# A change to a kernel

A Trainium2 kernel in raw Bass. Each change is traced through the code before it is run; then its result is given, and at the end why.

## The inputs

From the reference program:

~~~python
kernel_name = 'mk_cond_resid_d4_seqx_r8_e43b29'
~~~

The reference program's inputs, by name, type and shape:

~~~text
x: float32 [64, 32, 512]
itok_B_0_15: int32 [64]
itok_B_0_7: int32 [64]
itok_Bx16_0_63: int32 [64, 16]
itok_B_207_1644: int32 [64]
L0_cond_weights: float32 [16, 32, 32]
L1_cond_W: float32 [512, 512]
L1_cond_Wr: float32 [8, 512]
L1_cond_A: float32 [8, 16, 512]
L1_cond_B: float32 [8, 512, 16]
L2_cond_weights: float32 [16, 32, 32]
L3_cond_Wq: float32 [4096, 512]
L3_cond_Wk: float32 [1024, 512]
L3_cond_Wv: float32 [1024, 512]
L3_cond_Wo: float32 [512, 4096]
L3_cond_q_norm_w: float32 [128]
L3_cond_k_norm_w: float32 [128]
L3_cond_k_cache: float32 [64, 32, 8, 128]
L3_cond_v_cache: float32 [64, 32, 8, 128]
~~~

## The kernel

This version passes the check below. Parts that the changes do not touch are left out, as marked.

~~~python
from contextlib import ExitStack
import concourse.bass as bass
from concourse import mybir
from concourse.alu_op_type import AluOpType as ALU
F32, F16, BF16 = mybir.dt.float32, mybir.dt.float16, mybir.dt.bfloat16
I32, U32 = mybir.dt.int32, mybir.dt.uint32
ACT = mybir.ActivationFunctionType
AX = mybir.AxisListType
SP = mybir.EngineType.SP
RMAX = bass.bass_isa.ReduceOp.max
ds = bass.ds
P = 128
B, S, D = 64, 32, 512
BT = P // S
NT = B // BT
# ... lines 16 to 18 left out
ER = E * R
ROUTE = E + ER
HD, HQ, HK = 128, 32, 8
REP = HQ // HK
PAGES, PS, NPP = 64, 32, 16
L = PS * NPP
LK = L + S
LC = L // P
# ... lines 27 to 32 stand in the diff
HALF = HD // 2
HALVES = ROT * HB
PG = HK * 2 * PS
EPS = 1e-6
SCALE = float(HD) ** -0.5
# ... lines 38 to 48 left out
WC = 1024
# ... lines 50 to 52 left out
def after(eng, sem, value):
    if not isinstance(value, int) or value > 0:
        eng.wait_ge(sem, value)
# ... lines 56 to 60 left out
    step(v.tensor_scalar(out=pow2[:, cols].bitcast(I32), in0=mag[:, cols].bitcast(I32), scalar1=EXPONENT,
                         scalar2=None, op0=ALU.bitwise_and))
    step(v.reciprocal(up[:, cols], pow2[:, cols]))
    step(v.tensor_scalar(out=up[:, cols], in0=up[:, cols], scalar1=TOP, scalar2=None, op0=ALU.mult))
    step(v.tensor_scalar(out=down[:, cols], in0=pow2[:, cols], scalar1=1.0 / TOP, scalar2=None, op0=ALU.mult))
# ... lines 66 to 72 stand in the diff
    if n == 1:
        return v.tensor_scalar(out=c[:, 0:1], in0=c[:, 0:1], scalar1=TINY, scalar2=None, op0=ALU.max)
    if n == 2:
        return v.tensor_scalar(out=c[:, 1:2].bitcast(I32), in0=c[:, 0:1].bitcast(I32), scalar1=EXPONENT,
# ... lines 77 to 88 left out
NO = 4
def store_buffers(ot1):
    lent = ot1[:, :, :, :].rearrange("p a h c -> p (a h c)")
    return ([lent[:, i * 2 * D:(i + 1) * 2 * D].bitcast(F16) for i in range(NO)],
            lent[:, NO * 2 * D:NO * 2 * D + 3 * NKV].rearrange("p (a m) -> p a m", a=3))
def store_new_keys(sp, t, j, src, kn_d, stored):
    w = PG // KB
    dst = kn_d[ds(t * BT, BT), :, j * w:(j + 1) * w].rearrange("b p c -> p b c")
    sp.dma_start(dst, src.rearrange("p (b c) -> p b c", b=BT)).then_inc(stored, 16)
def store_new_values(sp, t, vp, vn_d, stored):
    for r, part in enumerate((0, 1, 2, 0)):
        sp.dma_start(vn_d[r, ds(t * P, P), :], vp[:, part, :]).then_inc(stored, 16)
def load_row_scales(sp, b, row_scale, rs_d, loaded):
    for h in range(HB):
        sp.dma_start(row_scale[h * S:(h + 1) * S, :], rs_d[ds(b * S, S), h * HK:(h + 1) * HK]).then_inc(loaded, 16)
# ... lines 104 to 111 stand in the diff
        page_row[0:1, ds(b * NPP + half * (NPP // 2), NPP // 2)], engines=(SP,), min_val=0,
        max_val=PAGES - 1, skip_runtime_bounds_check_because="page numbers are below PAGES")[1]
# ... lines 114 to 122 stand in the diff
            load_page(sp, half * (NPP // 2) + j, page, keys, k_d, loaded)
def load_fresh(sp, b, fresh, vn_d, loaded):
    for r in range(BT):
        sp.dma_start(fresh[r * S:(r + 1) * S, :, :].rearrange("p h c -> p (h c)"),
                     vn_d[r, ds(b * S, S), :]).then_inc(loaded, 16)
def conditional_residual(nc, x, per_row, lens, pages, mixers, lin_t, route_t, b_t, w_t, wo_t, q_norm, k_norm,
                         k_t, v_rows, inv_freq, out):
    x_v = x.rearrange("(t b) s d -> t (b s) d", b=BT)
    out_v = out.rearrange("(t b) s d -> t (b s) d", b=BT)
    x3_d = nc.dram_tensor("x3_scratch", (NT, P, D), F32).ap()
    k_d = nc.dram_tensor("k_parts", (PAGES, P, PG), F16).ap()
    v_d = nc.dram_tensor("v_parts", (PAGES * PS, HK * 2 * HD), F16).ap()
# ... lines 135 to 141 stand in the diff
    with whole:
        def keep(name, shape, dt):
            return whole.enter_context(nc.sbuf_tensor(name, shape, dt))
        ident = keep("ident", [P, P], F32)
        ident16 = keep("ident16", [P, P], F16)
# ... lines 147 to 152 left out
        oscale = keep("oscale", [P, 1], F32)
        v_idx = keep("v_idx", [P, B * LC], I32)
        lens_f = keep("lens_f", [P, B], F32)
        iota = keep("iota", [P, L], F16)
        w = keep("w", [P, WN, KD, 2, WC], F16)
        ROOM = (NPP + 1) * HK * 2 * PS + HK * 2 * P + EV * HK * 2 * HD + HK * HD + 4 * NPP
        room = keep("room", [P, ROOM], F16)
        rscale = [keep(f"rscale{i}", [P, HK], F32) for i in range(2)]
# ... lines 161 to 190 left out
        values1 += [take([HK, 2, HD], F16) for _ in range(LC - EV)]
        values0 += [take([HK, 2, HD], F16) for _ in range(LC - EV)]
        wo_here = columns[:, half:2 * half].rearrange("p (h two d) -> p h two d", two=2, d=D)
        samples = ((keys0, keys1), (query0, query1), (values0, values1), (fresh0, fresh1), rscale, page0)
        ot1 = keep("ot1", [P, 2, HQ, P], BF16)
        inv = [keep(f"inv{i}", [P, HALVES], F32) for i in range(2)]
        out_q = [whole.enter_context(nc.semaphore(f"stored_heads{i}")) for i in range(4)]
        v_out, rs_out = (whole.enter_context(nc.semaphore(s)) for s in ("stored_values", "stored_scales"))
        stores = (out_q, v_out, rs_out)
        early, early_values = (whole.enter_context(nc.semaphore(s)) for s in ("early_samples", "early_values"))
        ab = ExitStack()
        with ab:
            def mid(name, shape, dt):
                return ab.enter_context(nc.sbuf_tensor(name, shape, dt))
# ... lines 205 to 212 left out
            xcol = [mid(f"xcol{i}", [P, 12], F32) for i in range(2)]
            xh = mid("xh", [P, D], F16)
            xl = mid("xl", [P, D], F16)
            xt0 = mid("xt0", [P, KD, 2, P], F16)
# ... lines 217 to 224 stand in the diff
    with ctx:
        def sb(name, shape, dt):
            return ctx.enter_context(nc.sbuf_tensor("mix_" + name, shape, dt))
        def sem(name):
            return ctx.enter_context(nc.semaphore("mix_" + name))
        NSRC = 8
# ... lines 231 to 234 left out
        blocks = sb("blocks", [P, BT, S], F32)
# ... lines 236 to 239 left out
        low = sb("low", [ER, D], F32)
        lent = ot1[:, :, :, :].rearrange("p a h c -> p (a h c)").bitcast(F32)
# ... lines 242 to 263 left out
        turns = ring[1][:, 0:NT * HALF].rearrange("p (t c) -> p t c", t=NT)
# ... lines 265 to 280 left out
        ps = [ctx.enter_context(nc.psum_tensor(f"mix_ps{j}", [P, D], F32)) for j in range(TI)]
# ... lines 282 to 293 left out
        margin, shares, routed, gated, h_turned, hg_t, experts, two, last_mix, three = (sem(s) for s in (
# ... lines 295 to 313 left out
        PARTS = ((0, 0, 0), (0, 0, 2), (3, 4, 3), (3, 4, 1))
# ... lines 315 to 318 left out
        def _(sp):
            def load_scan(q):
                src = sources[q // NSRC][q % NSRC]
                sp.dma_start(ring[q % 2][:, :].rearrange("p (n m) -> p n m", m=src.shape[2]), src
                             ).then_inc(ring_in[q % 2], 16)
            def store(g):
                for j in range(TI):
                    sp.wait_ge(three, g * TI + j + 1)
                    sp.dma_start(x3_d[g * TI + j], xc[j][:, :]).then_inc(stored, 16)
# ... lines 328 to 335 left out
            sp.dma_start(lens_i[:, :], lens.rearrange("(o b) -> o b", o=1).to_broadcast([P, B])).then_inc(inputs, 16)
# ... lines 337 to 341 left out
            sp.dma_start(low[:, :], b_t).then_inc(kept, 16)
# ... lines 343 to 350 left out
            for g in range(NG):
# ... lines 352 to 370 left out
                if g == 2:
                    sp.wait_ge(stored, TI * 16)
                    for i in range(2):
                        sp.dma_start(x3[i][:, :], x3_d[i]).then_inc(x3_in, 16)
# ... lines 375 to 420 left out
        def _(pool):
# ... lines 422 to 432 left out
            nc.gpsimd.tensor_copy(ident16[:, :], ident[:, :]).then_inc(made, 1)
# ... lines 434 to 489 left out
        def _(pe):
# ... lines 491 to 497 left out
            def turn_local(n, bank, cols):
                pe.wait_ge(local, n + 1)
                nc.tensor.transpose(bank[0:2, 0:P], pow2[:, cols], ident[:, :]).then_inc(rows, 1)
            def turn_input():
# ... lines 502 to 504 left out
                for k in range(KD):
                    for h, part in enumerate((xh, xl)):
                        at = (2 * k + h) * P
                        last = nc.tensor.transpose(both_parts[:, at:at + P], part[:, k * P:(k + 1) * P], ident16[:, :])
                last.then_inc(x_turned, 1)
# ... lines 510 to 514 left out
            for g in range(NG):
                t = g * TI
                for j in range(TI):
                    pe.wait_ge(one, t + j + 1)
                    for k in range(KD):
                        last = nc.tensor.transpose(ps[j][:, k * P:(k + 1) * P], xb[j][:, k * P:(k + 1) * P],
                                                   ident[:, :])
                    last.then_inc(turned, 1)
                if g == 0:
                    pe.wait_ge(kept, 3 * 16)
                for j in range(TI):
                    pe.wait_ge(one_t, t + j + 1)
                    for k in range(KD):
                        last = mm(ps[j][:, 0:ROUTE], x1t[j][:, k * P:(k + 1) * P], route[:, k, :], start=(k == 0),
                                  stop=(k == KD - 1))
                    last.then_inc(routed, 1)
# ... lines 531 to 534 left out
                for j in range(TI):
                    pe.wait_ge(gated, t + j + 1)
                    nc.tensor.transpose(ps[j][:, 0:P], hg[j][:, :], ident[:, :]).then_inc(h_turned, 1)
                for j in range(TI):
                    pe.wait_ge(hg_t, t + j + 1)
                    mm(base[j][:, :], hgt[j][:, :], low[:, :], start=False, stop=True).then_inc(experts, 1)
# ... lines 541 to 544 left out
                for j in range(TI):
# ... lines 546 to 548 left out
                    pe.wait_ge(two, t + j + 1)
# ... lines 550 to 553 left out
        def _(dve):
# ... lines 555 to 631 left out
            for t in range(NT):
                last = v.tensor_scalar(out=bias[:, t, :], in0=iota8[:, :], scalar1=small[:, 2, t:t + 1],
                                       scalar2=LANG_BIAS, op0=ALU.is_equal, op1=ALU.mult)
            step(last)
            for g in range(NG):
# ... lines 637 to 715 left out
                for j in range(TI):
                    dve.wait_ge(experts, t + j + 1)
                    after(dve, stored, TI * 16 * g)
                    v.tensor_tensor(xc[j][:, :], base[j][:, :], xb[j][:, :], ALU.add).then_inc(two, 1)
# ... lines 720 to 724 left out
            dve.wait_ge(x_turned, 1)
            step(v.tensor_copy(xt[:, :, :, :].rearrange("p k h c -> p (k h c)"), ps[0][:, :].bitcast(F16)))
            x3_of(NG - 1, range(2))
            spread_to(1, ps[1], slice(0, 2))
# ... lines 729 to 735 stand in the diff
            return ctx.enter_context(nc.sbuf_tensor("proj_" + name, shape, dt))
        def sem(name):
            return ctx.enter_context(nc.semaphore("proj_" + name))
        NB, NR = 4, 4
        LATE = 3
        xt = [xt0, sb("xt1", [P, KD, 2, P], F16)]
        square = [sb(f"square{i}", [P, HB, HD], BF16) for i in range(2)]
# ... lines 743 to 747 left out
        rn = [sb(f"rn{i}", [P, D], F32) for i in range(NR)]
        kr, v32 = xc[0:KB], xc[KB:KB + VB]
        lent = ot1[:, :, :, :].rearrange("p a h c -> p (a h c)")
        turned, vp = store_buffers(ot1)
        blk = [ctx.enter_context(nc.psum_tensor(f"proj_blk{i}", [P, D], F32)) for i in range(NB)]
        tq = [ctx.enter_context(nc.psum_tensor(f"proj_tq{i}", [P, D], F32)) for i in range(2)]
# ... lines 754 to 758 left out
        tab_done, sum_done, kn_done, tq_done, high, low = (sem(s) for s in (
            "tables", "rotated", "keys_normalised", "heads_turned", "heads_high", "heads_low"))
        out_q, v_out, rs_out = stores
# ... lines 762 to 766 left out
        keys, query, values, fresh, rscale, page0 = samples
# ... lines 768 to 782 left out
        scale_chain, wo_row, wo_most, iota_int, iota_done = (sem(s) for s in (
            "scale_chain", "wo_row", "wo_most", "iota_int", "iota"))
        pages_in = sem("pages_in")
        craw = [sb(f"chunk{i}", [P, SC], F32) for i in range(3)]
        cparts = [sb(f"chunk_parts{i}", [P, 2 * SC], F16) for i in range(2)] + [
            lent[:, NO * 2 * D + 3 * NKV:NO * 2 * D + 3 * NKV + 2 * SC].bitcast(F16)]
        c_in = [sem(f"chunk_in{i}") for i in range(3)]
        c_out = [sem(f"chunk_stored{i}") for i in range(3)]
        c_high, c_low = sem("chunk_high"), sem("chunk_low")
        def store_of(t, n):
            count, at = divmod(t * ROT + n, NO)
# ... lines 794 to 799 stand in the diff
                return src, dst[:, :, 0], dst[:, :, 1]
            src = tq[n % 2][:, :].rearrange("p (h b s) -> p b h s", h=HB, b=BT)
            dst = buf[:, :].rearrange("p (b h two s) -> p b h two s", b=BT, two=2, h=HB)
            return src, dst[:, :, :, 0], dst[:, :, :, 1]
# ... lines 804 to 810 left out
        key_c = (k_t.rearrange("(c n) p m -> c p n m", n=2 * halves),
                 k_d.rearrange("(c n) p m -> c p n m", n=2 * halves))
        value_c = (v_rows.rearrange("(c p) (n m) -> c p n m", p=P, m=SC),
                   v_d.rearrange("(c p) (n m) -> c p n m", p=P, m=2 * SC))
        out_c = (wo_t.rearrange("(c n p) m -> c p n m", p=P, n=2),
                 wo_d.rearrange("p (c n) h m -> c p n (h m)", n=2))
        CHUNKS_ALL = NT * CHUNKS
        PARTS = CHUNKS_ALL // 3
# ... lines 819 to 826 left out
        def chunk(i, m):
            kind, at = divmod(m, PARTS)
            n = halves if kind == 0 else 1
            at, half = divmod(at, 2)
            return (key_c, value_c, out_c)[kind][i][ds(at, 1), :, half * n:(half + 1) * n].rearrange(
# ... lines 832 to 839 left out
        def heads_at(t, step):
            if step < 0:
                return None if is_tile(t, 0) else heads_at(t - 1, step + BLK)
            at = step - LATE
# ... lines 844 to 849 stand in the diff
            return None if is_tile(t, 0) else (t - 1, n + BLK - NB)
        @block.sync
        def _(sp):
            def store_heads(t, n):
                idx = t * ROT + n
                sp.wait_ge(high, idx + 1)
# ... lines 856 to 862 stand in the diff
                    store_new_keys(sp, t, n - QB, src, kn_d, out_q[at])
            def store_values(t):
                sp.wait_ge(vmid, (t + 1) * VB)
                sp.wait_ge(vlow, (t + 1) * VB)
                store_new_values(sp, t, vp, vn_d, v_out)
            def store_scales(t, p):
                sp.wait_ge(inv_done, t + 1)
                sp.dma_start(rs_d[ds(t * P, P), :], inv[p][:, 0:HQ]).then_inc(rs_out, 16)
            def load_chunk(m):
                src = chunk(0, m)
                sp.dma_start(craw[m % 3][:, :].rearrange("p (n m) -> p n m", n=src.shape[1]), src
                             ).then_inc(c_in[m % 3], 16)
            def store_chunk(m):
                dst = chunk(1, m)
                sp.wait_ge(c_low, m + 1)
                sp.dma_start(dst, cparts[m % 3][:, :].rearrange("p (n m) -> p n m", n=dst.shape[1])
# ... lines 879 to 896 left out
            sp.dma_start(page0, pages[0:2, :].rearrange("(o b) j -> o (b j)", o=1)).then_inc(pages_in, 16)
            def first_sample():
                for i in range(NO):
                    sp.wait_ge(out_q[i], 16 * -(-ROT // NO))
                sp.wait_ge(v_out, 16 * 4)
                sp.wait_ge(rs_out, 16)
                sp.wait_ge(pages_in, 16)
                sp.wait_ge(wo_scaled, 1)
                sp.wait_ge(iota_done, 2)
# ... lines 906 to 912 stand in the diff
                    early_pages[:] = pages_of(nc, 0, half, page0)
                if half < 2:
                    for j in (at, at + 1):
                        load_page(sp, half * (NPP // 2) + j, early_pages[j], keys[0], k_d, early)
                if n == 8:
                    load_fresh(sp, 0, fresh[0], vn_d, early)
                if n in (9, 10):
                    load_row_scales(sp, n - 9, rscale[n - 9], rs_d, early)
            early_pages = []
            def second_sample(n):
                if n == 2:
                    sp.wait_ge(early, SAMPLE + 16 * HB)
                sp.wait_ge(blk_done, (NT - 1) * BLK + n // 2 * 2)
                half, at = divmod((n - 2) * 2, NPP // 2)
                if at == 0 and half < 2:
                    early_pages[:] = pages_of(nc, 1, half, page0)
                if half < 2:
# ... lines 930 to 936 stand in the diff
                    load_fresh(sp, 1, fresh[1], vn_d, early)
            def body(t, p):
                for n in range(BLK):
                    if chunk_at(t, n) is not None:
# ... lines 941 to 945 left out
                    if heads_at(t, n - 2):
                        store_heads(*heads_at(t, n - 2))
                    if n == 7 and not is_tile(t, 0):
                        store_values(t - 1)
                    if n == 4 and not is_tile(t, NT - 2) and not is_tile(t, NT - 1):
# ... lines 951 to 954 left out
                        sp.dma_start(x3[p][:, :], x3_d[ds(t + 2, 1)].rearrange("o p d -> (o p) d")
# ... lines 956 to 971 left out
            store_heads(NT - 1, QB - 1)
# ... lines 973 to 975 left out
        def _(pe):
            mm = nc.tensor.matmul
            def turn_heads(t, n):
                idx = t * ROT + n
                if n < QB:
                    pe.wait_ge(sum_done, idx + 1)
                    src = rn[n % NR]
# ... lines 983 to 990 stand in the diff
                last.then_inc(tq_done, 1)
            def bank_free(t, n):
                if n < ROT:
                    pe.wait_ge(rot_done, t * ROT + n + 1)
                else:
                    pe.wait_ge(v_read, t * VB + n - ROT + 1)
            def body(t, p):
                after(pe, xturned, 2 * 16 * t)
                for n in range(BLK):
# ... lines 1000 to 1004 left out
                    chunk, at = divmod(n * D, WC)
                    for k in range(KD):
                        wh, wl = (w[:, chunk, k, h, at:at + D] for h in range(2))
                        mm(out, xt[p][:, k, 0, :], wh, start=(k == 0), stop=False)
# ... lines 1009 to 1015 stand in the diff
                    nc.tensor.transpose(wo_ps[0:1, 0:P], pow2[:, 2:3], ident[:, :]).then_inc(wo_row, 1)
                if t == WO_TILES + 1:
                    pe.wait_ge(iota_done, 2)
                    pe.wait_ge(wo_most, 1)
                    mm(wo_ps[:, P:P + 1], ones[0:1], most_wo[0:1], start=True, stop=True).then_inc(wo_reduced, 1)
            tiles(pe, body)
            for n in range(QB, ROT):
                turn_heads(NT - 1, n)
        @block.scalar
        def _(act):
            copy = lambda out, in_, **kw: nc.scalar.activation(out, in_, ACT.Copy, **kw)
            def x_high(t, p):
                act.wait_ge(scaled, t)
                after(act, xturned, 2 * 16 * (t - 1))
# ... lines 1030 to 1036 stand in the diff
                copy(dst, src).then_inc(high, 1)
            def squares(t, n):
                after(act, sq_done, t * ROT + n - 1)
                for h in range(HB):
                    at = h * QB + n if n < QB else HQ + (n - QB) * HB + h
                    last = nc.scalar.activation(square[n % 2][:, h, :], blk[n % NB][:, h * HD:(h + 1) * HD], ACT.Square,
                                                accum_out=ss[:, 0, at:at + 1])
                last.then_inc(sq_done, 1)
            def normalise_keys(t, p, j):
                act.wait_ge(sum_done, t * ROT + QB + j + 1)
                act.wait_ge(inv_done, t + 1)
                for h in range(HB):
                    cols = slice(h * HD, (h + 1) * HD)
                    at = HQ + j * HB + h
                    last = copy(kr[j][:, cols], kr[j][:, cols], scale=inv[p][:, at:at + 1])
                last.then_inc(kn_done, 1)
# ... lines 1053 to 1069 left out
            def body(t, p):
                for n in range(BLK):
# ... lines 1072 to 1096 left out
                    if n >= ROT:
                        j = n - ROT
# ... lines 1099 to 1107 left out
            heads_high(NT - 1, QB)
            middle(NT - 1, 1)
            heads_high(NT - 1, QB + 1)
        @block.gpsimd
        def _(pool):
            g = nc.gpsimd
            def tables(t, p):
                after(pool, rot_done, (t - 1) * ROT)
                for i in range(2):
                    for tab, trig, w in ((ta, cos, wa), (tb, sin, wb)):
                        last = g.tensor_tensor(tab[p][:, i, :].rearrange("p (h c) -> p h c", h=2),
                                               trig[:, ds(t, 1), :].to_broadcast([P, 2, HALF]),
                                               w[:, i, :].rearrange("p (h c) -> p h c", h=2), ALU.mult)
                last.then_inc(tab_done, 1)
            def add(t, n):
# ... lines 1123 to 1137 stand in the diff
                g.tensor_tensor(v32[j][:, :], v32[j][:, :], vp[:, 0, j * D:(j + 1) * D], ALU.subtract
                                ).then_inc(rest1, 1)
            def rest_low(t, j):
                pool.wait_ge(vmid, t * VB + j + 1)
                g.tensor_tensor(vp[:, 2, j * D:(j + 1) * D], v32[j][:, :], vp[:, 1, j * D:(j + 1) * D],
                                ALU.subtract).then_inc(vlow, 1)
            def first_values():
                for i in range(3):
                    pool.wait_ge(c_out[i], 16 * SPLIT)
                for c in range(EV):
                    g.indirect_dma_start(out=values[0][c][:, :, :].rearrange("p h two d -> p (h two d)"), out_offset=None,
                                         in_=v_d, in_offset=bass.IndirectOffsetOnAxis(v_idx[:, c:c + 1].bitcast(U32), 0)
                                         ).then_inc(early_values, 16)
            def later_values(c):
                if c == LC:
                    pool.wait_ge(early_values, 16 * EV)
# ... lines 1154 to 1156 left out
                g.indirect_dma_start(out=values[c // LC][c % LC][:, :, :].rearrange("p h two d -> p (h two d)"),
                                     out_offset=None, in_=v_d,
                                     in_offset=bass.IndirectOffsetOnAxis(v_idx[:, c:c + 1].bitcast(U32), 0)
                                     ).then_inc(early_values, 16)
            def body(t, p):
                for n in range(ROT):
# ... lines 1163 to 1182 left out
            g.iota(iota_i, pattern=[[1, L]], base=0, channel_multiplier=0).then_inc(iota_int, 1)
            pool.wait_ge(iota_int, 1)
            g.tensor_copy(iota[:, :], iota_i).then_inc(iota_done, 1)
# ... lines 1186 to 1191 left out
        def _(dve):
# ... lines 1193 to 1204 left out
            def mean(t, p):
                dve.wait_ge(sq_done, (t + 1) * ROT)
# ... lines 1207 to 1228 left out
            def rotate(t, p, n):
                idx = t * ROT + n
                if n == 0:
                    dve.wait_ge(tab_done, t + 1)
                dve.wait_ge(sq_done, idx + 1)
                after(dve, sum_done, idx - 1)
                src = blk[n % NB][:, :].rearrange("p (h c) -> p h c", h=HB)
                cos_w = ta[p][:, n // QB, :].unsqueeze(1).to_broadcast([P, HB, HD])
                v.tensor_tensor(ra[n % 2][:, :].rearrange("p (h c) -> p h c", h=HB), src, cos_w, ALU.mult)
                src = blk[n % NB][:, :].rearrange("p (h two c) -> p h two c", h=HB, two=2)[:, :, ::-1, :]
# ... lines 1239 to 1242 left out
            def heads_low(t, n):
                dve.wait_ge(high, t * ROT + n + 1)
                src, hi, lo = head_views(t, n)
                v.tensor_tensor(lo, src, hi, ALU.subtract).then_inc(low, 1)
# ... lines 1247 to 1261 left out
            def body(t, p):
# ... lines 1263 to 1286 left out
                if t == WO_TILES + 1:
# ... lines 1288 to 1290 left out
                    v.tensor_tensor(oscale[:, :], down[:, 1:2], down[:, 2:3], ALU.mult).then_inc(wo_scaled, 1)
# ... lines 1292 to 1307 left out
            dve.wait_ge(vlow, (NT - 1) * VB)
            j, bank, scale = VB - 1, blk[(BLK - 1) % NB], col[(NT - 1) % 2][:, 6:7]
            for to in (v32[j][:, :], vp[:, 0, j * D:(j + 1) * D]):
                last = v.tensor_scalar(out=to, in0=bank[:, :], scalar1=scale, scalar2=None, op0=ALU.mult)
# ... lines 1312 to 1318 stand in the diff
    START = 1
    ctx = ExitStack()
    with ctx:
        def sb(name, shape, dt):
            return ctx.enter_context(nc.sbuf_tensor("att_" + name, shape, dt))
        def sem(name):
            return ctx.enter_context(nc.semaphore("att_" + name))
        keys, query, values, fresh, rscale, page0 = samples
        norm = [sb(f"norm{i}", [P, LK], F32) for i in range(2)]
        WOH = 4
        HERE = wo_here.shape[1]
        wo_rest = sb("wo", [P, HQ - HERE, 2, D], F16)
        page_row = sb("page_row", [1, B * NPP], I32)
        idx = [sb(f"idx{i}", [P, LC], U32) for i in range(2)]
        mask = [sb(f"mask{i}", [P, S + L + S], F32) for i in range(2)]
        prob = [sb(f"prob{i}", [P, LK], F32) for i in range(2)]
        col = [sb(f"col{i}", [P, 4], F32) for i in range(2)]
        parts = [sb(f"parts{i}", [P, BT, S], F16) for i in range(2)]
        tph = [sb(f"tph{i}", [P, L + P], F16) for i in range(2)]
        tpl = [sb(f"tpl{i}", [P, L], F16) for i in range(2)]
        ot = [sb("ot0", [P, 2, HQ, P], BF16), ot1]
# ... lines 1340 to 1343 left out
        tr = [ctx.enter_context(nc.psum_tensor(f"att_tr{i}", [P, D], F32)) for i in range(2)]
        tr_new = ctx.enter_context(nc.psum_tensor("att_tr_new", [P, P], F16))
        o_ps = ctx.enter_context(nc.psum_tensor("att_o", [P, D], F32))
        y_ps = ctx.enter_context(nc.psum_tensor("att_y", [P, D], F32))
        wo_in, unmasked = [sem(f"wo_in{i}") for i in range(2)], sem("unmasked")
        kq_in = [sem(f"keys_in{i}") for i in range(2)]
# ... lines 1350 to 1354 left out
        idx_done, idx_seen, qk_seen = sem("idx"), sem("idx_seen"), sem("scores_seen")
# ... lines 1356 to 1369 left out
        def quad_views(quad, k, p):
            bi, half = divmod(k, HK // QUAD)
            heads = slice(half * QUAD * REP, (half + 1) * QUAD * REP)
            src = quad[:, :].rearrange("p (h s) -> p h s", s=S)
            return src, [ot[p][:, a, heads, bi * S:(bi + 1) * S] for a in range(2)]
        WO_BEHIND = {0: (0, 1, 2, 3, 4, 5), 4: (6,), 5: (7,)}
        def wo_of(first, last):
            return wo_here[:, first:last] if last <= HERE else wo_rest[:, first - HERE:last - HERE]
        out_q, v_out, rs_out = stores
# ... lines 1379 to 1384 left out
        def cached(q):
            return (slice(0, L), slice(L, LK)) if q == 0 else (slice(S, LK), slice(0, S))
        def row_scale(i):
            bi, h = divmod(i, HK)
            return rscale[bi % 2][:, h:h + 1]
# ... lines 1390 to 1394 left out
        def _(sp):
            def load(t, bi):
                p = bi % 2
                b = t * BT + bi
                if b == 2:
                    for heads in out_q:
                        sp.wait_ge(heads, 16 * (NT * ROT // len(out_q)))
                    sp.wait_ge(v_out, 16 * NT * 4)
# ... lines 1403 to 1409 stand in the diff
                if c >= 2:
                    sp.wait_ge(wo_in[c % 2], 16 * (c // 2))
                heads = (c * WOH, (c + 1) * WOH)
                sp.dma_start(wo_of(*heads), wo_d[:, heads[0]:heads[1], :, :]).then_inc(wo_in[c % 2], 16)
            def result(t, p):
                sp.wait_ge(res_done, t + 1)
                sp.dma_start(out_v[ds(t, 1)].rearrange("o p d -> (o p) d"), res[p][:, :]).then_inc(stored[p], 16)
            def body(t, p, past):
                for bi in range(BT):
                    if past or bi > 1:
                        load(t, bi)
                    for c in WO_BEHIND.get(t * BT + bi, ()):
                        load_wo(c)
                    if bi == 1 and past == 2:
                        result(t - 2, p)
                after(sp, stored[p], 8 * t - 8 * p)
                sp.dma_start(res[p][:, :], x3_d[ds(t, 1)].rearrange("o p d -> (o p) d")).then_inc(x_in[p], 16)
            turned, vp = store_buffers(ot1)
            for j in range(KB):
                at = ((NT - 1) * ROT + QB + j) % NO
                store_new_keys(sp, NT - 1, j, turned[at], kn_d, out_q[at])
            store_new_values(sp, NT - 1, vp, vn_d, v_out)
            sp.dma_start(page_row[:, :], pages.rearrange("(o b) j -> o (b j)", o=1)).then_inc(pages_in, 16)
# ... lines 1433 to 1439 left out
        def _(pool):
            g = nc.gpsimd
            def gather(b, p, c):
                if c == 0:
                    after(pool, pv_done, (b - 1) * HK)
                    g.tensor_copy(idx[p][:, :], v_idx[:, ds(b * LC, LC)]).then_inc(idx_done, 1)
# ... lines 1446 to 1458 left out
            def out_low(t, k, p):
                pool.wait_ge(o_kept, t * (U // QUAD) + k + 1)
                src, dst = quad_views(of, k, p)
                g.tensor_tensor(dst[1], src, dst[0], ALU.subtract).then_inc(ol_done, 1)
            def body(t, p, past):
                for i in range(U):
# ... lines 1465 to 1468 left out
                    bi, c = i // HK + 1, i % HK - (HK - LC)
                    if c >= 0 and (bi < BT or t < NT - 1) and t * BT + bi > 1:
                        gather(t * BT + bi, bi % 2, c)
# ... lines 1472 to 1478 left out
        def _(pe):
            mm = nc.tensor.matmul
            def scores(t, i):
                bi, h = divmod(i, HK)
                p, q = bi % 2, i % 2
                n = t * U + i
# ... lines 1485 to 1491 stand in the diff
                nh, nl = keys[p][:, NPP, h, 0, :], keys[p][:, NPP, h, 1, :]
                old, new = (sc[q][:, part] for part in cached(q))
                old = old.rearrange("p (n s) -> p n s", s=PS)
                for a, k, kn, start, stop in ((qh, kh, nh, True, False), (qh, kl, nl, False, False),
                                              (ql, kh, nh, False, True)):
                    mm(old, a, k, start=start, stop=stop)
                    last = mm(new, a, kn, start=start, stop=stop)
                last.then_inc(qk_done, 1)
            def turn(n, q):
# ... lines 1501 to 1503 left out
                for c in range(LC):
                    last = nc.tensor.transpose(tr[q][:, c * P:(c + 1) * P], old[:, c * P:(c + 1) * P], ident[:, :])
                last.then_inc(tr_done, 1)
            def turn_new(n, q):
                pe.wait_ge(new_done, n + 1)
                after(pe, tn_done, n)
                nc.tensor.transpose(tr_new[:, :], parts[q][:, :, :].rearrange("p a s -> p (a s)"), ident16[:, :]
                                    ).then_inc(trn_done, 1)
            def weigh(t, i):
                bi, h = divmod(i, HK)
                p, q = bi % 2, i % 2
                n = t * U + i
                if isinstance(n, int) and n == 0:
                    pe.wait_ge(early_values, 16 * 2 * LC)
# ... lines 1518 to 1532 left out
            def project(t, p, h):
# ... lines 1534 to 1539 left out
                for a, w, start, stop in ((0, 0, True, False), (0, 1, False, False), (1, 0, False, True)):
                    last = mm(y_ps[:, :], ot[p][:, a, h, :], wo_of(h, h + 1)[:, 0, w, :], start=(h == 0 and start),
                              stop=(h == HQ - 1 and stop))
                if h == HQ - 1:
                    last.then_inc(y_done, 1)
# ... lines 1545 to 1565 left out
        def _(act):
            copy = lambda out, in_, **kw: nc.scalar.activation(out, in_, ACT.Copy, **kw)
            def exps(n, i, q):
                act.wait_ge(nb_done, n + 1)
                nc.scalar.activation(prob[q][:, :], prob[q][:, :], ACT.Exp, bias=col[q][:, 1:2],
                                     scale=row_scale(i), accum_out=col[q][:, 2:3]).then_inc(exp_done, 1)
            def high(n, q):
# ... lines 1573 to 1579 left out
            def keep_out(t, k, p):
# ... lines 1581 to 1584 left out
                src, dst = quad_views(o_ps, k, p)
# ... lines 1586 to 1604 left out
        def _(dve):
# ... lines 1606 to 1612 left out
            def maximum(t, i):
                bi, h = divmod(i, HK)
                q = i % 2
                n = t * U + i
                if h == 0:
# ... lines 1618 to 1621 left out
                    dve.wait_ge(mask_done, t * BT + bi + 1)
                after(dve, norm_done, n - 1)
                hold(dve, qk_done, n + 1, qk_seen)
                at = S if q == 0 else 0
# ... lines 1626 to 1641 left out
            def low(n, q):
# ... lines 1643 to 1711 left out
~~~

## The check

Each version is built for the chip and then run in the instruction-level simulator with its race detector on. The run must end, and the outputs must be finite and agree with the reference within bounds. A version can fail by a data race, a semaphore race, a deadlock, NaN or inf, wrong values, a read of memory that it has not written, or a refusal by the build. The simulator fills memory that was never written with NaN and refuses most reads of bytes that still belong to an earlier tile.

## Change 1, to the kernel above

~~~diff
--- before.py
+++ after.py
@@ -27,6 +27,8 @@
 NQ, NKV = HQ * HD, HK * HD
 NW = NQ + 2 * NKV
 QB, KB, VB = NQ // D, NKV // D, NKV // D
+RB = 2
+TB = QB - RB
 ROT = QB + KB
 BLK = ROT + VB
 HB = D // HD
@@ -66,7 +68,7 @@
 def raw_part(w, k, c):
     return w[:, c, k].rearrange("p h m -> p (h m)").bitcast(F32)
 X_SCALED, X_STEPS = 5, 8
-SAMPLE = 16 * (NPP + 2 + HB + BT)
+SAMPLE = 16 * (NPP + 3 + HB + BT)
 def input_scale(v, c, x, vw, up, n):
     if n == 0:
         return v.tensor_reduce(c[:, 0:1], x[:, :], AX.X, ALU.max, apply_absolute_value=True)
@@ -104,8 +106,11 @@
 def load_new_keys(sp, b, keys, kn_d, loaded):
     sp.dma_start(keys[:, NPP].rearrange("p h two s -> p (h two s)"),
                  kn_d[ds(b, 1)].rearrange("o p m -> (o p) m")).then_inc(loaded, 16)
-def load_query(sp, t, bi, query, q_d, loaded):
-    sp.dma_start(query[:, :, :, :].rearrange("p h two c -> p h (two c)"),
+def load_query(sp, t, bi, query, q_d, qr_d, loaded):
+    b = t * BT + bi
+    sp.dma_start(query[:, TB:QB].rearrange("p g two (h s) -> p (g two h) s", s=S), qr_d[ds(b * S, S), :],
+                 transpose=True).then_inc(loaded, 16)
+    sp.dma_start(query[:, 0:TB].rearrange("p h two c -> p h (two c)"),
                  q_d[ds(t, 1), :, :, bi, :].rearrange("o g p c -> p (o g) c")).then_inc(loaded, 16)
 def pages_of(nc, b, half, page_row):
     return nc.values_load_multi_w_load_instructions(
@@ -114,9 +119,9 @@
 def load_page(sp, n, page, keys, k_d, loaded):
     sp.dma_start(keys[:, n].rearrange("p h two s -> p (h two s)"),
                  k_d[ds(page, 1)].rearrange("o p m -> (o p) m")).then_inc(loaded, 16)
-def load_sample(nc, sp, b, t, bi, keys, query, row_scale, page_row, k_d, kn_d, q_d, rs_d, loaded):
+def load_sample(nc, sp, b, t, bi, keys, query, row_scale, page_row, k_d, kn_d, q_d, qr_d, rs_d, loaded):
     load_new_keys(sp, b, keys, kn_d, loaded)
-    load_query(sp, t, bi, query, q_d, loaded)
+    load_query(sp, t, bi, query, q_d, qr_d, loaded)
     load_row_scales(sp, b, row_scale, rs_d, loaded)
     for half in range(2):
         for j, page in enumerate(pages_of(nc, b, half, page_row)):
@@ -135,7 +140,8 @@
     wo_d = nc.dram_tensor("wo_parts", (P, HQ, 2, D), F16).ap()
     kn_d = nc.dram_tensor("k_new_parts", (B, P, PG), F16).ap()
     vn_d = nc.dram_tensor("v_new_parts", (BT, B * S, NKV), BF16).ap()
-    q_d = nc.dram_tensor("q_parts", (NT, QB, P, BT, 2 * HB * S), F16).ap()
+    q_d = nc.dram_tensor("q_parts", (NT, TB, P, BT, 2 * HB * S), F16).ap()
+    qr_d = nc.dram_tensor("q_row_parts", (B * S, RB * 2 * D), F16).ap()
     max_d = nc.dram_tensor("weights_most", (P, 2), F32).ap()
     rs_d = nc.dram_tensor("q_row_scales", (B * S, HQ), F32).ap()
     whole = ExitStack()
@@ -217,8 +223,8 @@
             mixing(nc, ident, ident16, mag, pow2, up, down, cs, vw, v_idx, lens_f, iota, max_d, ot1, cos, sin, wa, wb, w, split_sems, x3, xc, stored, xcol, xh, xl, xt0, per_row,
                    lens, mixers, lin_t, route_t, b_t, w_t, q_norm, k_norm, inv_freq, k_t, v_rows, x_v, x3_d, taker())
             projections(nc, ident, ident16, mag, pow2, up, down, oscale, iota, cs, vw, cos, sin, wa, wb, w, split_sems, x3, xc, stored, xcol, xh, xl, xt0, samples, ot1, inv, stores, early, early_values, taker, v_idx, pages, wo_t, k_t,
-                        v_rows, x3_d, q_d, rs_d, kn_d, vn_d, k_d, v_d, wo_d)
-        attention(nc, ident, ident16, oscale, iota, v_idx, lens_f, samples, ot1, stores, early, early_values, wo_here, k_d, v_d, kn_d, vn_d, q_d, rs_d, wo_d, x3_d, out_v, pages)
+                        v_rows, x3_d, q_d, qr_d, rs_d, kn_d, vn_d, k_d, v_d, wo_d)
+        attention(nc, ident, ident16, oscale, iota, v_idx, lens_f, samples, ot1, stores, early, early_values, wo_here, k_d, v_d, kn_d, vn_d, q_d, qr_d, rs_d, wo_d, x3_d, out_v, pages)
 def mixing(nc, ident, ident16, mag, pow2, up, down, cs, vw, v_idx, lens_f, iota, max_d, ot1, cos, sin, wa, wb, w, split_sems, x3, xc, stored, xcol, xh, xl, xt, per_row, lens,
            mixers, lin_t, route_t, b_t, w_t, q_norm, k_norm, inv_freq, k_t, v_rows, x_v, x3_d, take):
     ctx = ExitStack()
@@ -729,7 +735,7 @@
             scales_of(v, step, mag, pow2, up, down, slice(0, 2))
             x3_of(NG - 1, range(2, TI))
 def projections(nc, ident, ident16, mag, pow2, up, down, oscale, iota, cs, vw, cos, sin, wa, wb, w, split_sems, x3, xc, x3_stored, col, xh, xl, xt0, samples, ot1, inv, stores, early, early_values, taker, v_idx, pages, wo_t, k_t, v_rows,
-                x3_d, q_d, rs_d, kn_d, vn_d, k_d, v_d, wo_d):
+                x3_d, q_d, qr_d, rs_d, kn_d, vn_d, k_d, v_d, wo_d):
     ctx = ExitStack()
     with ctx:
         def sb(name, shape, dt):
@@ -794,6 +800,8 @@
             return at, count
         def head_views(t, n):
             buf = turned[store_of(t, n)[0]]
+            if TB <= n < QB:
+                return rn[n % NR][:, :], buf[:, 0:D], buf[:, D:2 * D]
             if n < QB:
                 src = tq[n % 2][:, :].rearrange("p (h b s) -> p b h s", h=HB, b=BT)
                 dst = buf[:, :].rearrange("p (b two h s) -> p b two h s", b=BT, two=2, h=HB)
@@ -844,6 +852,8 @@
             if at < 0:
                 return None if is_tile(t, 0) or at + ROT < QB else (t - 1, ROT + at)
             return (t, at) if at < QB else None
+        def turns(t, n):
+            return t * (ROT - RB) + (n + 1 if n < TB else n + 1 - RB)
         def unread(t, n):
             if n >= NB:
                 return t, n - NB
@@ -856,7 +866,9 @@
                 sp.wait_ge(low, idx + 1)
                 at, _ = store_of(t, n)
                 src = turned[at][:, :]
-                if n < QB:
+                if TB <= n < QB:
+                    dst = qr_d[ds(t * P, P), (n - TB) * 2 * D:(n - TB + 1) * 2 * D]
+                elif n < QB:
                     dst = q_d[ds(t, 1), n].rearrange("o p b c -> (o p) b c")
                     sp.dma_start(dst, src.rearrange("p (b c) -> p b c", b=BT)).then_inc(out_q[at], 16)
                 else:
@@ -906,7 +918,7 @@
                 for i in range(3):
                     sp.wait_ge(c_out[i], 16 * SPLIT)
                 load_new_keys(sp, 0, keys[0], kn_d, early)
-                load_query(sp, 0, 0, query[0], q_d, early)
+                load_query(sp, 0, 0, query[0], q_d, qr_d, early)
             def first_rest(n):
                 half, at = divmod(n * 2, NPP // 2)
                 if at == 0 and half < 2:
@@ -930,7 +942,7 @@
                     for j in (at, at + 1):
                         load_page(sp, half * (NPP // 2) + j, early_pages[j], keys[1], k_d, early)
                 if n == 5:
-                    load_query(sp, 0, 1, query[1], q_d, early)
+                    load_query(sp, 0, 1, query[1], q_d, qr_d, early)
                 if n == 6:
                     load_new_keys(sp, 1, keys[1], kn_d, early)
                 if n == BLK - 2:
@@ -983,8 +995,9 @@
                 else:
                     pe.wait_ge(kn_done, t * KB + n - QB + 1)
                     src = kr[n - QB]
-                after(pe, high, idx - 1)
-                after(pe, low, idx - 1)
+                held = idx - 1 if n < TB else idx - 1 - RB
+                after(pe, high, held)
+                after(pe, low, held)
                 for h in range(HB):
                     last = nc.tensor.transpose(tq[n % 2][:, h * P:(h + 1) * P], src[:, h * P:(h + 1) * P],
                                                ident[:, :])
@@ -1009,7 +1022,7 @@
                         mm(out, xt[p][:, k, 0, :], wl, start=False, stop=False)
                         last = mm(out, xt[p][:, k, 1, :], wh, start=False, stop=(k == KD - 1))
                     last.then_inc(blk_done, 1)
-                    if heads_at(t, n):
+                    if heads_at(t, n) and not TB <= heads_at(t, n)[1] < QB:
                         turn_heads(*heads_at(t, n))
                 if t == WO_TILES:
                     pe.wait_ge(wo_local, 1)
@@ -1030,7 +1043,10 @@
                 copy(xh[:, :], x3[p][:, :], scale=col[p][:, 2:3]).then_inc(xhigh, 1)
             def heads_high(t, n):
                 idx = t * ROT + n
-                act.wait_ge(tq_done, idx + 1)
+                if TB <= n < QB:
+                    act.wait_ge(sum_done, idx + 1)
+                else:
+                    act.wait_ge(tq_done, turns(t, n))
                 at, stored = store_of(t, n)
                 after(act, out_q[at], stored * 16)
                 src, dst, _ = head_views(t, n)
@@ -1123,15 +1139,12 @@
                 pool.wait_ge(rot_done, t * ROT + n + 1)
                 if t == 0 and n == QB:
                     pool.wait_ge(x3_stored, 16 * NT)
-                if n >= QB:
-                    after(pool, tq_done, (t - 1) * ROT + n + 1)
-                    out = kr[n - QB]
-                elif n >= NR:
-                    pool.wait_ge(tq_done, t * ROT + n - NR + 1)
-                    out = rn[n % NR]
-                else:
-                    after(pool, tq_done, (t - 1) * ROT + n + QB - NR + 1)
-                    out = rn[n % NR]
+                out = kr[n - QB] if n >= QB else rn[n % NR]
+                last_t, last = (t, n - NR) if NR <= n < QB else (t - 1, n if n >= QB else n + QB - NR)
+                if TB <= last < QB:
+                    after(pool, low, last_t * ROT + last + 1)
+                elif last_t >= 0:
+                    pool.wait_ge(tq_done, turns(last_t, last))
                 g.tensor_tensor(out[:, :], ra[n % 2][:, :], rb[n % 2][:, :], ALU.add).then_inc(sum_done, 1)
             def rest(t, j):
                 pool.wait_ge(v_read, t * VB + j + 1)
@@ -1312,7 +1325,7 @@
             last.then_inc(v_read, 1)
             for j in range(KB):
                 heads_low(NT - 1, QB + j)
-def attention(nc, ident, ident16, oscale, iota, v_idx, lens_f, samples, ot1, stores, early, early_values, wo_here, k_d, v_d, kn_d, vn_d, q_d, rs_d, wo_d, x3_d,
+def attention(nc, ident, ident16, oscale, iota, v_idx, lens_f, samples, ot1, stores, early, early_values, wo_here, k_d, v_d, kn_d, vn_d, q_d, qr_d, rs_d, wo_d, x3_d,
               out_v, pages):
     U = BT * HK
     QUAD = 4
@@ -1403,7 +1416,7 @@
                     sp.wait_ge(rs_out, 16 * NT)
                 after(sp, qk_done, (b - 1) * HK)
                 after(sp, exp_done, (b - 1) * HK)
-                load_sample(nc, sp, b, t, bi, keys[p], query[p], rscale[p], page_row, k_d, kn_d, q_d, rs_d, kq_in[p])
+                load_sample(nc, sp, b, t, bi, keys[p], query[p], rscale[p], page_row, k_d, kn_d, q_d, qr_d, rs_d, kq_in[p])
                 after(sp, pv_done, (b - 1) * HK)
                 load_fresh(sp, b, fresh[p], vn_d, vn_in[p])
             def load_wo(c):
@@ -1485,7 +1498,7 @@
                 if h == 0:
                     if (t, bi) == (0, 1):
                         pe.wait_ge(early, 2 * SAMPLE)
-                    after(pe, kq_in[p], (NPP + 2 + HB) * 16 * (t * (BT // 2) + bi // 2))
+                    after(pe, kq_in[p], (NPP + 3 + HB) * 16 * (t * (BT // 2) + bi // 2))
                 after(pe, max_done, n)
                 qh, ql = query[p][:, h, 0, :], query[p][:, h, 1, :]
                 kh, kl = keys[p][:, 0:NPP, h, 0, :], keys[p][:, 0:NPP, h, 1, :]
~~~

### Trace

1. Hunks in order.
- Constants: RB = 2, TB = QB - RB.
- SAMPLE: NPP + 2 becomes NPP + 3.
- load_query: a transposing DMA from qr_d into query[:, TB:QB], and a plain DMA into query[:, 0:TB].
- load_sample, mixing, projections and attention signatures carry qr_d.
- q_d shrinks to TB groups; qr_d (B*S, RB*2*D) F16 is new.
- head_views: for TB <= n < QB it returns rn[n % NR] and the two halves of the turned buffer.
- turns(t, n): a new count for tq_done.
- store_heads: a new branch for TB <= n < QB.
- turn_heads: waits on high and low use held.
- PE body skips turn_heads for the row blocks.
- heads_high: waits on sum_done for row blocks, else tq_done >= turns.
- Pool add: the reuse waits are rewritten with low and turns.
- Attention: the kq_in threshold uses NPP + 3 + HB.

2. Numbers. HQ = 32, HD = 128, D = 512, so NQ = 4096, NKV = 1024. QB = 8, KB = VB = 2, ROT = 10, BLK = 12, TB = 6. BT = 4, NT = 16, NO = 4, NR = 4. The row blocks are n = 6 and 7.

3. Do the PE counts agree? Turned blocks per tile are 0..5, 8, 9, eight in all, and ROT - RB = 8. turns(0, 0) = 1, turns(0, 5) = 6, turns(0, 8) = 8 + 1 - 2 = 7, turns(0, 9) = 8, turns(1, 0) = 9. This is exactly the order of `last.then_inc(tq_done, 1)`.

4. Is a tq bank free when PE rewrites it? For n = 8, bank tq[0] was last used by n = 4, idx 4, which needs high and low >= 5; held = 8 - 1 - 2 = 5. For n = 9, n = 5 used tq[1] and needs 6; held = 6. For (1, 0), idx 10, the last user was idx 8, needing 9; held = 9. A middle trip, (0, 3): held = 2 covers idx 1. Bank reuse is ordered.

5. Is rn safe under Pool's add? (0, 4) overwrites rn[0] after turns(0, 0) = 1. (0, 6) overwrites rn[2] after the turn of n = 2, count 3. (1, 2) overwrites rn[2], last held by row block (0, 6): `after(pool, low, last_t * ROT + last + 1)` gives low >= 7. DVE's heads_low(0, 6) itself waits for high >= 7, so both readers have finished. (1, 0) takes last = (0, 4), turns 5. Keys at t = 1, n = 8 take (0, 8), turns 7. At t = 0, last_t = -1: for n = 0, last = 4 and `elif last_t >= 0` skips; for n = 2, last = 6 and the value -10 + 7 = -3 is skipped by after. Since `turned[store_of(t, n)[0]]` indexes a Python list with a divmod result, t is a plain integer here and these comparisons are settled at build time.

6. Is the row layout consistent? rn[n % NR] is [P, 512], with hi to buf[:, 0:512] and lo to buf[:, 512:1024]. A qr_d row is 2 × 2 × 512 = 2048 elements in order (g, two, h, c). The load transposes [32, 2048] into [128, 16, 32], matching "p (g two h) s" with 16 = 2·2·4. The dtype is 2-byte and 32 rows and 2048 columns are multiples of 16. The issuer is SP, and the Trainium skill's DMA page permits transposes only on HWDGE with SBUF as destination; SP issues all of them, so there is one transposing stream. Shapes agree.

7. Who writes qr_d? The changed store_heads is:
`if TB <= n < QB:`
`    dst = qr_d[ds(t * P, P), (n - TB) * 2 * D:(n - TB + 1) * 2 * D]`
`elif n < QB:`
`    dst = q_d[...]`
`    sp.dma_start(dst, src.rearrange(...)).then_inc(out_q[at], 16)`
`else:`
`    store_new_keys(...)`
The dma_start is indented inside the elif body, next to the q_d assignment. In the first branch only the name dst is bound. After the else comes `def store_values(t)`, so no common DMA follows. For n = 6 and 7 nothing is stored and out_q[at] gets no increment.

8. What waits on those increments? `count, at = divmod(t * ROT + n, NO)` then `return at, count`. In heads_high, `after(act, out_q[at], stored * 16)`. The count still includes row blocks. ACT by idx:
- idx 0..3: count 0, no wait.
- idx 4..7: count 1, out_q[at] >= 16, met by the stores of idx 0..3.
- idx 8: at 0, count 2, needs 32 from idx 0 and 4; both stored.
- idx 9: at 1, count 2, needs 32 from idx 1 and 5; both stored.
- idx 10, that is (1, 0): at 2, count 2, needs 32. The stores are idx 2 (16) and idx 6 (none). The value stays at 16.

9. Could anything else raise out_q[2] before that? Later uses of buffer 2 are idx 14, 18 and on; their stores follow `sp.wait_ge(high, idx + 1)`, and high cannot pass 10 while ACT is stuck at idx 10. Attention's last key stores stand after the projections on SP. So the wait can never be met. The left-out ACT lines decide only at which n of tile 1 it arrives.

10. Who stops with it? SP's store_heads(1, 0) waits for high >= 11, DVE's heads_low(1, 0) waits for high >= 11, and PE's turn of idx 12 needs high >= 11. SP's first_sample also wants `out_q[i] >= 16 * 3`. Its read of the unwritten qr_d is therefore never reached, so stale or NaN data is not what shows first.

11. Remaining places. Transfers per sample: pages 16, new keys 1, query 2, scales HB = 4, fresh BT = 4, which is NPP + 3 + HB + BT. The attention count without fresh is NPP + 3 + HB. Both match. b == 2 in attention waits for `16 * (NT * ROT // 4)` = 640 on each out_q, also unreachable.

12. Weighing. The missing store leaves out_q[2] and out_q[3] short by 16 from tile 0 on, and ACT's first head of tile 1 waits for a value nobody produces. This holds on every schedule and precedes any read of qr_d. A refusal of the transposing DMA's access pattern by the build is a small residual possibility. The forecast is that the run stops in a deadlock during the second projection tile.

Verdict before the run: it deadlocks (chance of passing: 2 in 100).

### Result

The version deadlocked.

~~~text
DeadlockException: Deadlock detected!
simulate(): machine quiescent with 7 timeline(s) still parked — deadlock:
  Core 0: ACT waits for SP, SP waits for ACT.
  Core 0: ACT is stuck at I-6353 (Activation, kernel.py:1039): stored_heads2 (Sem102) is 16 and must be >= 32. SP I-1542 (DMACopy, kernel.py:873) would add 16, but comes 1 instruction after I-1541, where SP is stuck; 30 more instructions would add to it.
  Core 0: SP is stuck at I-1541 (EventSemaphore, just before kernel.py:873): proj_heads_high (Sem194) is 10 and must be >= 11. ACT I-6353 (Activation, kernel.py:1039) would add 1, but ACT is stuck at it; 149 more instructions would add to it.
  Core 0: DVE is stuck at I-9376 (TensorTensor, kernel.py:1259): proj_heads_high (Sem194) is 10 and must be >= 11. ACT I-6353 (Activation, kernel.py:1039) would add 1, but ACT is stuck at it; 149 more instructions would add to it.
  Core 0: PE is stuck at I-3071 (EventSemaphore, just before kernel.py:1002): proj_heads_high (Sem194) is 10 and must be >= 11. ACT I-6353 (Activation, kernel.py:1039) would add 1, but ACT is stuck at it; 149 more instructions would add to it.
  Core 0: PL is stuck at I-8542 (EventSemaphore, just before kernel.py:1148): proj_products (Sem183) is 14 and must be >= 15. DVE I-9380 (TensorTensor, kernel.py:1254) would add 1, but comes 3 instructions after I-9376, where DVE is stuck; 145 more instructions would add to it.
~~~

## Trying a fix

Steps 7 and 8 of the trace found this fault: `store_heads` only binds `dst` for n = 6 and 7. The message agrees: `stored_heads2` is 16 and must be >= 32, with `proj_heads_high` stopped at 10. The row branch needs its own store and increment.

~~~diff
--- before.py
+++ after.py
@@ -869,4 +869,5 @@
                 if TB <= n < QB:
                     dst = qr_d[ds(t * P, P), (n - TB) * 2 * D:(n - TB + 1) * 2 * D]
+                    sp.dma_start(dst, src).then_inc(out_q[at], 16)
                 elif n < QB:
                     dst = q_d[ds(t, 1), n].rearrange("o p b c -> (o p) b c")
~~~

Both sides of the new DMA are [128, 1024] F16. Each tile again makes ten stores, so `out_q[2]` reaches 32 before idx 10, and each of the four semaphores reaches 640 in the end. The store fills `qr_d` before the transposing load reads it. The remaining risk is that load, which never ran before: its layout, or its row offset in the attention loop, could still be wrong. The counts elsewhere agree, so a pass is likely. Chance of passing: 82 in 100.

The patched version passed the check.

The pass confirms that the row store with its increment closes the deadlock, and that the transposing loads, now fed real data, give values within the bounds. It was not run on a chip. The patch cures the fault: the store moves data that the first branch never moved. It adds no wait: its increments serve the buffer-reuse waits and the waits before the sample loads that were already there, and it gives up no part of the change. The code shows no other branch in need of it.

## Why change 1 failed

The rule comes from the code: a wait for at least 32 cannot pass when only 16 can arrive first. Before the change every block's branch in `store_heads` issued a transfer that incremented `out_q[at]`, so the count from `store_of` and the stores agreed. A chip would hang on the same waits, and the Trainium skill's "Debugging Trainium Hangs" names unsatisfiable semaphore waits as a usual cause; not run.

The trace in hindsight. The forecast of the trace was right, and steps 7, 8 and 10 decided it. One item of step 1 is false: it lists `mixing` among the signatures that carry `qr_d`, but the diff leaves `def mixing` and its call unchanged. Nothing in the forecast rests on it. Step 5's claim that `t` is a plain integer fits the message: after block 10, 149 further increments of `high` remain of 160. The 30 further increments of the buffer 2 semaphore also recount: 37 later blocks less 7 unstored row blocks. The result settles step 12's doubt about the transposing DMA, since the build accepted it. The patched version, which first feeds those loads real data, supports the layout of step 6 in the simulator only.

To carry over. When a change splits a branch that ends in a DMA with a semaphore increment, check that each new branch issues its own transfer and increment, and recount every buffer-reuse wait whose index formula still counts the split-off blocks.
